# A change to a kernel

A Trainium2 kernel in raw Bass. Each change is traced through the code before it is run; then its result is given, and at the end why.

## The inputs

From the reference program:

~~~python
kernel_name = 'mk_prb_d1_jaxref_r8_a93fec'
_drawn_inputs = setup_inputs
def setup_inputs(seed: int=0):
    np.random.seed(seed)
    _w = jnp.asarray
    def _L0_attn_setup():
        import jax, jax.numpy as jnp
        import numpy as np
        import math
        FEATURE_DIM = 128
        NUM_HEADS = 16
        HEAD_SIZE = FEATURE_DIM // NUM_HEADS
        key = jax.random.key(seed)
        ks = jax.random.split(key, 5)
        B, T, C = (4, 256, FEATURE_DIM)
        scale = 1.0 / math.sqrt(C)
        x = jax.random.normal(ks[0], (B, T, C), dtype=jnp.float32)
        W_qkv = jax.random.uniform(ks[1], (3 * C, C), jnp.float32, -scale, scale)
        b_qkv = jax.random.uniform(ks[2], (3 * C,), jnp.float32, -scale, scale)
        W_out = jax.random.uniform(ks[3], (C, C), jnp.float32, -scale, scale)
        b_out = jax.random.uniform(ks[4], (C,), jnp.float32, -scale, scale)
        return {'x': x, 'W_qkv': W_qkv, 'b_qkv': b_qkv, 'W_out': W_out, 'b_out': b_out}
    _L0_attn_in = _L0_attn_setup()
    def _L0_ffn_setup():
        import jax, jax.numpy as jnp
        import numpy as np
        BLOCK = 16
        _GRID = jnp.array([0.0, 0.5, 1.0, 1.5, 2.0, 3.0, 4.0, 6.0], dtype=jnp.float32)
        _MID = jnp.array([0.25, 0.75, 1.25, 1.75, 2.5, 3.5, 5.0], dtype=jnp.float32)
        def fp4_quant_dequant(x):
            shape = x.shape
            xb = x.reshape(shape[:-1] + (shape[-1] // BLOCK, BLOCK))
            scale = jnp.max(jnp.abs(xb), axis=-1, keepdims=True) / 6.0
            scale = jnp.maximum(scale, jnp.float32(1e-12))
            xn = xb / scale
            idx = jnp.searchsorted(_MID, jnp.abs(xn))
            q = _GRID[idx] * jnp.sign(xn) * scale
            return q.reshape(shape)
        def fp4_linear(x, w):
            xq = fp4_quant_dequant(x)
            wq = fp4_quant_dequant(w)
            return jnp.einsum('bsk,nk->bsn', xq, wq)
        key = jax.random.key(seed)
        k1, k2, k3, k4 = jax.random.split(key, 4)
        H, I = (128, 352)
        x = jax.random.normal(k1, (4, 512, H), dtype=jnp.float32)
        w_gate = jax.random.normal(k2, (I, H), dtype=jnp.float32) * 0.02
        w_up = jax.random.normal(k3, (I, H), dtype=jnp.float32) * 0.02
        w_down = jax.random.normal(k4, (H, I), dtype=jnp.float32) * 0.02
        return {'x': x, 'w_gate': w_gate, 'w_up': w_up, 'w_down': w_down}
    _L0_ffn_in = _L0_ffn_setup()
    _d = {'L0_attn_x': _L0_attn_in['x'], 'L0_attn_W_qkv': _L0_attn_in['W_qkv'], 'L0_attn_b_qkv': _L0_attn_in['b_qkv'], 'L0_attn_W_out': _L0_attn_in['W_out'], 'L0_attn_b_out': _L0_attn_in['b_out'], 'L0_ffn_w_gate': _L0_ffn_in['w_gate'], 'L0_ffn_w_up': _L0_ffn_in['w_up'], 'L0_ffn_w_down': _L0_ffn_in['w_down']}
    _x0 = _d['L0_attn_x']
    _d['L0_attn_x'] = jax.random.normal(jax.random.fold_in(jax.random.key(seed), 1), (4, 1024, 128), dtype=_x0.dtype)
    del _x0
    return _d
def setup_inputs(seed=0):
    import zlib
    import numpy as np
    out = dict(_drawn_inputs(seed))
    spreads = {}
    factors = {'L0_attn_W_qkv': 3.095,
     'L0_ffn_w_gate': 5.652,
     'L0_ffn_w_up': 5.494,
     'L0_ffn_w_down': 5.517,
     'L0_attn_b_qkv': 3.08}
    for name, (base, spread) in spreads.items():
        noise = np.random.default_rng([zlib.crc32(name.encode()), seed]).standard_normal(out[name].shape)
        drawn = base * np.exp(spread * noise) if base else spread * noise
        out[name] = jnp.asarray(drawn.astype(out[name].dtype))
    for name, factor in factors.items():
        out[name] = (out[name] * factor).astype(out[name].dtype)
    return out
~~~

## The kernel

This version passes the check below. Parts that the changes do not touch are left out, as marked.

~~~python
from contextlib import ExitStack
import concourse.bass as bass
from concourse import mybir
F32 = mybir.dt.float32
BF16 = mybir.dt.bfloat16
I32 = mybir.dt.int32
ALU = mybir.AluOpType
ACT = mybir.ActivationFunctionType
AX_X = mybir.AxisListType.X
P = 128
B, T, C = 4, 1024, 128
H, HS = 16, 8
FF = 352
BLOCK = 16
TILES = B * T // P
BT = T // P
CT = 4
CW = CT * P
CHUNKS = TILES // CT
HG = 4
GB = H // HG
GROUPS = B * GB
FT = [(0, 128), (128, 128), (256, 96)]
EPS = 1e-5
SCALE = HS ** -0.5
QPART = [0, 0, 1, 1, 0, 2]
KPART = [0, 1, 0, 1, 2, 0]
NPAIR = len(QPART)
PARTS = 3
KROWS = NPAIR * HS
MROWS = 3
SROWS = KROWS + MROWS
HALF_Q = 16
ORDER = (1, 3, 0, 2)
STEPS = 2 * BT
LEAD = 12
LATE = STEPS - LEAD + 1
LATE_ORDER = (1, 0, 3, 2)
UNITS = {5: 1, 6: 1, 7: 1, 8: 2, 9: 2, 10: 1, 11: 1, 12: 1, 13: 1, 14: 1, 15: 1}
PSLOTS = 4
STACK_DMAS = 4
HB = CT * FF // BLOCK
WSTEPS, XSTEPS, HSTEPS = 9, 9, 7
FIRST_JOB, JOBS = 4, 4
ENTRIES = STEPS * HG + JOBS
def wait(eng, sem, value):
    if not (isinstance(value, int) and value <= 0):
        eng.wait_ge(sem, value)
def entry(s, j):
    return s * HG + j + max(0, min(s - FIRST_JOB, JOBS))
def build(nc, x, wqkv, bqk_in, bv_in, wout, bout, wgate, wup, wdown, out):
    x_t = x.rearrange("b (n p) c -> p (b n) c", p=P)
    out_t = out.rearrange("b (n p) c -> p (b n) c", p=P)
    stacks_dram = nc.dram_tensor("stacks_dram", (2, 2, 2 * GROUPS, KROWS, 2 * CW), BF16).ap()
    o_dram = nc.dram_tensor("o_dram", (GROUPS, P, T), F32).ap()
    rden_dram = nc.dram_tensor("rden_dram", (GROUPS, HG, T), F32).ap()
    rowmax_dram = nc.dram_tensor("rowmax_dram", (2, MROWS, 32, P), BF16).ap()
    with ExitStack() as ctx:
        def sb(name, shape, dt):
            return ctx.enter_context(nc.sbuf_tensor(name, shape, dt))
        def sem(name):
            return ctx.enter_context(nc.semaphore(name))
        bank = [ctx.enter_context(nc.psum_tensor(f"bank{i}", [P, 512], F32)) for i in range(3)]
        mxbank = [ctx.enter_context(nc.psum_tensor(f"mxbank{i}", [P, 1024], F32)) for i in range(2)]
        obank = ctx.enter_context(nc.psum_tensor("obank", [P, 512], F32))
# ... lines 66 to 73 left out
        def carve(of, n, m):
            room = rooms[of]
            at = room[1]
            room[1] += n * m
            assert room[1] <= room[0].shape[1]
            return room[0][:, at:at + n * m].rearrange("p (n m) -> p n m", n=n)
        x_all = sb("x_all", [P, TILES, C], F32)
# ... lines 81 to 93 left out
        spread = sb("spread", [P, P], F32)
        att = carve("h_all", 2, 512)
        arec = carve("h_all", 2, 512)
        res = carve("h_all", CHUNKS, CT * P)
        WN = 6 * P + FF
# ... lines 99 to 128 left out
        o_e = sb("o_e", [P, 2, 512], F32)
# ... lines 130 to 145 left out
        parts_out = [sem(f"parts_out{half}") for half in range(2)]
        gate_up_psum, silu_ready, gated = sem("gate_up_psum"), sem("silu_ready"), sem("gated")
        h_scales, h_scaled, h_binades, h_step = sem("h_scales"), sem("h_scaled"), sem("h_binades"), sem("h_step")
        hq_ready, bias_added, res_ready = sem("hq_ready"), sem("bias_added"), sem("res_ready")
        ones_in, vg_zero = sem("ones_in"), sem("vg_zero")
        stacks_in, max_psum, max_read, max_step = sem("stacks_in"), sem("max_psum"), sem("max_read"), sem("max_step")
        mxT_ready = sem("mxT_ready")
        mrow_ready, mrow_out, qrow_in = sem("mrow_ready"), sem("mrow_out"), sem("qrow_in")
        score_psum, probs_ready, pv_done, o_evac, vg_ready = sem("score_psum"), sem("probs_ready"), sem("pv_done"), sem("o_evac"), sem("vg_ready")
        o_out, den_in, rden_ready, rden_out = sem("o_out"), sem("den_in"), sem("rden_ready"), sem("rden_out")
        oT_in, att_ready, den_psum, proj_psum = [sem(f"oT_in{b}") for b in range(B)], sem("att_ready"), sem("den_psum"), sem("proj_psum")
        last_step, last_ready = sem("last_step"), sem("last_ready")
        out_ready, out_done = sem("out_ready"), sem("out_done")
        def ring(G, e):
            at = e - entry(LATE, 0)
            if G < GROUPS - 1 or at < 0:
                return bank[e % 3]
            if at % 4 == 3:
                return mxbank[1][:, 512:1024]
            return bank[(entry(LATE, 0) + at % 4) % 3]
        def order(G, s):
            return LATE_ORDER if G == GROUPS - 1 and s >= LATE else ORDER
        def blocks(ap):
            return ap.rearrange("p (n k) -> p n k", k=BLOCK)
        def block_scales(dve, src, n, scales, at, done):
            am, sc, r0, rs = (scales[:, i, 0:n] for i in range(4))
            nc.vector.tensor_reduce(am, blocks(src), AX_X, ALU.max, apply_absolute_value=True).then_inc(quant_step, 1)
            dve.wait_ge(quant_step, at + 1)
            nc.vector.tensor_scalar(sc, am, 1.0 / 6.0, 1e-12, ALU.mult, ALU.max).then_inc(quant_step, 1)
            dve.wait_ge(quant_step, at + 2)
            nc.vector.reciprocal(r0, sc).then_inc(quant_step, 1)
            dve.wait_ge(quant_step, at + 3)
            nc.vector.tensor_scalar(rs, r0, 1.0 - 2.0 ** -23, None, ALU.mult).then_inc(done, 1)
        def times_scale(engine, dst, src, scale, n):
            return engine.tensor_tensor(blocks(dst), blocks(src), scale.unsqueeze(2).to_broadcast([P, n, BLOCK]), ALU.mult)
        def binades(a, b):
            return nc.vector.tensor_scalar(b.bitcast(I32), a.bitcast(I32), 0x7F800000, None, ALU.bitwise_and)
        def round_offset(b):
            return nc.vector.tensor_scalar(b, b, 1.0, 1.5 * 2.0 ** 22, ALU.max, ALU.mult)
        def h_chunk(c):
            return h_all[:, bass.ds(c * (CT * FF), CT * FF)]
        block = ctx.enter_context(nc.Block())
        @block.sync
        def _(sp):
            Q = TILES // 4
            sp.dma_start(x_all[:, 0:Q, :], x_t[:, 0:Q, :]).then_inc(x_in[0], 16)
            sp.wait_ge(wpad_ok, 1)
            f2, rows2 = FT[2]
# ... lines 194 to 199 left out
            for i in range(1, 4):
                sp.dma_start(x_all[:, i * Q:(i + 1) * Q, :], x_t[:, i * Q:(i + 1) * Q, :]).then_inc(x_in[1], 16)
            sp.dma_start(wqkvT[:, :, :], wqkv).then_inc(b_in, 16)
            sp.dma_start(bqk[:, :], bqk_in).then_inc(b_in, 16)
# ... lines 204 to 215 left out
            def store_parts(b, half):
                c = b * 2 + half
                for qk, order in enumerate((QPART, KPART)):
                    sp.wait_ge(part3, c * 2 + qk + 1)
                    for j, part in enumerate(order):
                        dst = stacks_dram[qk, half, b * (2 * GB):(b + 1) * (2 * GB), HS * j:HS * (j + 1), :]
                        sp.dma_start(dst, qk_p[:, half, qk, part, :]).then_inc(parts_out[half], 16)
            def load_stacks(G, par):
                for p in range(2):
                    for qk, dst in enumerate((qst, kst)):
                        sp.dma_start(dst[64 * p:64 * p + KROWS, par, :, :, :],
                                     stacks_dram[qk, :, G * 2 + p, :, :].rearrange("h r t -> r h t")).then_inc(stacks_in, 16)
            def max_rows(G, half, par):
                u = G * 2 + half
                sp.wait_ge(mrow_ready, u + 1)
                for j in range(MROWS):
                    dst = rowmax_dram[half, j, :, :].rearrange("n (a t) -> a n t", a=4)
                    sp.dma_start(dst, mrow[:, half, j, :]).then_inc(mrow_out, 16)
                sp.wait_ge(mrow_out, (u + 1) * (MROWS * 16))
                for p in range(2):
                    src = rowmax_dram[half, :, 8 * p:8 * p + 8, :].rearrange("j n t -> j (n t)")
                    sp.dma_start(qst[64 * p + KROWS:64 * p + SROWS, par, half, :, :], src).then_inc(qrow_in, 16)
            def store_sums(G, half):
                sp.wait_ge(o_evac, G * 2 + half + 1)
                sp.dma_start(o_dram[G, :, half * 512:(half + 1) * 512], o_e[:, half, :]).then_inc(o_out, 16)
            def flat(dram, G):
                return dram[G, :, :].rearrange("h (a t) -> (h a) t", t=HG * T // P)
            def load_dens(G, par):
                wait(sp, o_out, (G + 1) * 32)
                src = o_dram[G, HS:P:32, :].rearrange("h (a t) -> h a t", t=HG * T // P)
                sp.dma_start(den[:, par, :], src).then_inc(den_in, 16)
            def store_rdens(G, par):
                sp.wait_ge(rden_ready, G + 1)
                sp.dma_start(flat(rden_dram, G), rden[:, par, :]).then_inc(rden_out, 16)
            def load_batch(b, groups=GB):
                heads, these = groups * HG, slice(b * GB, b * GB + groups)
                src = o_dram[these, :, :].rearrange("g (k r) t -> (g k) r t", r=32)[:, 0:HS, :]
                sp.dma_start(oT[0:heads * HS, b, :], src).then_inc(oT_in[b], 16)
                rd = rden_dram[these, :, :].rearrange("g h t -> (g h) t")
                sp.dma_start(rdenT[0:heads * HS, b, :], rd.unsqueeze(1).to_broadcast([heads, HS, T])).then_inc(oT_in[b], 16)
            def store_result(c):
                sp.wait_ge(out_ready, c + 1)
                sp.dma_start(out_t[:, c * CT:(c + 1) * CT, :],
                             res[:, c, :].rearrange("p (n c) -> p n c", n=CT)).then_inc(out_done, 16)
            def group(G, par, first, last):
                if not last:
                    wait(sp, score_psum, G * ENTRIES)
                    load_stacks(G + 1, 1 - par)
                if not first:
                    store_sums(G - 1, 1)
                if last:
                    sp.wait_ge(rden_out, (GROUPS - GB) * 16)
                    sp.wait_ge(hq_ready, CHUNKS)
                    load_batch(B - 2)
                    load_dens(G - 1, 1 - par)
                max_rows(G, 1, par)
                if not first and not last:
                    load_dens(G - 1, 1 - par)
                if G % GB == GB - 1 and GB < G < GROUPS - 1:
                    b = G // GB - 1
                    sp.wait_ge(rden_out, (b + 1) * (GB * 16))
                    load_batch(b)
                if not last:
                    store_sums(G, 0)
                if not first:
                    store_rdens(G - 1, 1 - par)
                if not last:
                    max_rows(G + 1, 0, 1 - par)
# ... lines 284 to 292 left out
                sp.wait_ge(parts_out[half], B * (2 * NPAIR * 16))
            max_rows(0, 0, 0)
            group(0, 0, True, False)
            for G in range(1, GROUPS):
                group(G, G % 2, False, G == GROUPS - 1)
            sp.wait_ge(rden_out, (GROUPS - 1) * 16)
            load_batch(B - 1, GB - 1)
            for c in range(CHUNKS):
                store_result(c)
            sp.wait_ge(out_done, 16 * CHUNKS)
        @block.gpsimd
        def _(pool):
            nc.gpsimd.memset(w_nat[:, 0:6 * P], 1.0).then_inc(wpad_ok, 1)
            nc.gpsimd.memset(ident[:, :], 0.0).then_inc(ident_z, 1)
            pool.wait_ge(ident_z, 1)
            nc.gpsimd.affine_select(out=ident[:, :], in_=ident[:, :], compare_op=ALU.not_equal, fill=1.0,
                                    base=0, pattern=[[-1, P]], channel_multiplier=1).then_inc(ident_ok, 1)
            nc.gpsimd.memset(v_all[:, :, :, :, HS:HS + 1], 1.0)
            nc.gpsimd.memset(minus_ones[:, :], -1.0)
# ... lines 312 to 320 left out
            def scale_h(c):
                pool.wait_ge(h_scales, c + 1)
                wait(pool, hq_ready, c)
                times_scale(nc.gpsimd, h_a, h_chunk(c), amax_h[:, 3, :], HB).then_inc(h_scaled, 1)
            def round_h(c):
                pool.wait_ge(h_binades, c + 1)
                nc.gpsimd.tensor_tensor(h_a, h_a, h_b, ALU.add).then_inc(h_step, 1)
                pool.wait_ge(h_step, c * 2 + 1)
                nc.gpsimd.tensor_tensor(h_a, h_a, h_b, ALU.subtract).then_inc(h_step, 1)
            def restore_h(c):
                pool.wait_ge(h_step, c * 2 + 2)
                times_scale(nc.gpsimd, hq[:, :, :].rearrange("p n f -> p (n f)"), h_a, amax_h[:, 1, :],
                            HB).then_inc(hq_ready, 1)
            down, downs = slice(6 * P, WN), slice(6 * P // BLOCK, WN // BLOCK)
            def scale_down():
                pool.wait_ge(gated, CHUNKS * CT)
                times_scale(nc.gpsimd, w_a[:, down], w_nat[:, down], amax_w[:, 3, downs], FF // BLOCK).then_inc(w_scaled, 1)
            def round_down():
                pool.wait_ge(w_binades, 1)
                nc.gpsimd.tensor_tensor(w_a[:, down], w_a[:, down], w_b[:, down], ALU.add).then_inc(w_rounded, 1)
                pool.wait_ge(w_rounded, 1)
                nc.gpsimd.tensor_tensor(w_a[:, down], w_a[:, down], w_b[:, down], ALU.subtract).then_inc(w_rounded, 1)
                pool.wait_ge(w_rounded, 2)
                times_scale(nc.gpsimd, w_nat[:, down], w_a[:, down], amax_w[:, 1, downs], FF // BLOCK).then_inc(wd_ready, 1)
            def add_bias(G):
                if G == 0:
                    pool.wait_ge(bias_folded, 1)
                xs = x_all[:, G * 2:G * 2 + 2, :]
                nc.gpsimd.tensor_tensor(xs, xs, bout_b[:, :].unsqueeze(1).to_broadcast([P, 2, P]),
                                        ALU.add).then_inc(bias_added, 1)
            def add_ffn(G):
                pool.wait_ge(probs_ready, G * ENTRIES + entry(FIRST_JOB + JOBS - 1, HG) + 1)
                pool.wait_ge(bias_added, G + 1)
                xs, k = x_all[:, G * 2:G * 2 + 2, :], G % 2 * 2
                nc.gpsimd.tensor_tensor(xs, xs, ffn[:, k:k + 2, :], ALU.add).then_inc(res_ready, 1)
            def group_values(G, par):
                wait(pool, pv_done, (G - 1) * STEPS)
                nc.gpsimd.tensor_copy(v_g[:, par, :, :, 0:HS + 1], v_all[:, G, :, :, :]).then_inc(vg_ready, 1)
# ... lines 359 to 372 left out
            def group(G, par, last):
                if not last:
                    group_values(G + 1, 1 - par)
                max_parts(G, 1)
                add_bias(G)
                if G % 2 == 0 and G < GROUPS - 2:
                    scale_h(G // 2 + 1)
                if G % 2 == 1 and not last:
                    round_h(G // 2 + 1)
                add_ffn(G)
                if not last:
                    max_parts(G + 1, 0)
                if G % 2 == 1 and not last:
                    restore_h(G // 2 + 1)
# ... lines 387 to 398 left out
        def _(dve):
            def statistics(i):
                for k in range(8):
                    s = nc.vector.bn_stats(stats[:, i * 8 + k, :], x_all[:, i * 8 + k, :])
                s.then_inc(stat_step, 1)
# ... lines 404 to 458 left out
            def down_offset():
                down = slice(6 * P, WN)
                dve.wait_ge(w_scaled, 1)
                binades(w_a[:, down], w_b[:, down]).then_inc(wd_binades, 1)
                dve.wait_ge(wd_binades, 1)
                round_offset(w_b[:, down]).then_inc(w_binades, 1)
            def scales_x(c):
                dve.wait_ge(xn_ready, c + 1)
                block_scales(dve, xn[:, c % 2, :], CW // BLOCK, amax, WSTEPS + c * XSTEPS, quant_step)
            xa, xb = q_tmp[:, 0, :], q_tmp[:, 1, :]
            def offset_x(c):
                at = WSTEPS + c * XSTEPS
                dve.wait_ge(quant_step, at + 4)
                times_scale(nc.vector, xa, xn[:, c % 2, :], amax[:, 3, :], CW // BLOCK).then_inc(quant_step, 1)
                dve.wait_ge(quant_step, at + 5)
                binades(xa, xb).then_inc(quant_step, 1)
                dve.wait_ge(quant_step, at + 6)
                round_offset(xb).then_inc(quant_step, 1)
            def round_x(c):
                at = WSTEPS + c * XSTEPS
                dve.wait_ge(quant_step, at + 7)
                nc.vector.tensor_tensor(xa, xa, xb, ALU.add).then_inc(quant_step, 1)
                dve.wait_ge(quant_step, at + 8)
                nc.vector.tensor_tensor(xa, xa, xb, ALU.subtract).then_inc(quant_step, 1)
            def restore_x(c):
                dve.wait_ge(quant_step, WSTEPS + (c + 1) * XSTEPS)
                wait(dve, xqT_psum, c - 1)
                times_scale(nc.vector, xq[:, c % 2, :], xa, amax[:, 1, :], CW // BLOCK).then_inc(xq_ready, 1)
            def remainders(c):
                for qk in range(2):
                    dve.wait_ge(part1, c * 2 + qk + 1)
                    nc.vector.scalar_tensor_tensor(out=qk_r[:, qk, :], in0=(bank[1], obank)[qk][:, :],
                                                   scalar=bqk[:, qk:qk + 1], in1=qk_p[:, c % 2, qk, 0, :],
                                                   op0=ALU.add, op1=ALU.subtract).then_inc(rem1, 1)
            def third_parts(c):
                for qk in range(2):
                    dve.wait_ge(part2, c * 2 + qk + 1)
                    nc.vector.tensor_tensor(qk_p[:, c % 2, qk, 2, :], qk_r[:, qk, :], qk_p[:, c % 2, qk, 1, :],
                                            ALU.subtract).then_inc(part3, 1)
            def gate(c, k):
                at = (c * CT + k) * FF
                dve.wait_ge(silu_ready, c * CT + k + 1)
                nc.vector.tensor_tensor(h_all[:, at:at + FF], silu[:, k, :], mxbank[k % 2][:, 512:512 + FF],
                                        ALU.mult).then_inc(gated, 1)
            HALF = CT * FF // 2
            def h_steps(c):
                return WSTEPS + CHUNKS * XSTEPS + c * HSTEPS
            def amax_part(c, n):
                wait(dve, hq_ready, c)
                src = h_all[:, c * 2 * HALF + n * HALF:c * 2 * HALF + (n + 1) * HALF]
                nc.vector.tensor_reduce(amax_h[:, 0, n * (HB // 2):(n + 1) * (HB // 2)], blocks(src), AX_X, ALU.max,
                                        apply_absolute_value=True).then_inc(quant_step, 1)
            def scale_and_inverse(c):
                am, sc, r0 = (amax_h[:, i, :] for i in range(3))
                dve.wait_ge(quant_step, h_steps(c) + 2)
                nc.vector.tensor_scalar(sc, am, 1.0 / 6.0, 1e-12, ALU.mult, ALU.max).then_inc(quant_step, 1)
                dve.wait_ge(quant_step, h_steps(c) + 3)
                nc.vector.reciprocal(r0, sc).then_inc(quant_step, 1)
            def shrink_inverse(c):
                dve.wait_ge(quant_step, h_steps(c) + 4)
                nc.vector.tensor_scalar(amax_h[:, 3, :], amax_h[:, 2, :], 1.0 - 2.0 ** -23, None,
                                        ALU.mult).then_inc(h_scales, 1)
            def binades_part(c, n):
                dve.wait_ge(h_scaled, c + 1)
                these = slice(n * HALF, (n + 1) * HALF)
                binades(h_a[:, these], h_b[:, these]).then_inc(quant_step, 1)
            def offset_part(c, n):
                dve.wait_ge(quant_step, h_steps(c) + 6 + n)
                these = slice(n * HALF, (n + 1) * HALF)
                s = round_offset(h_b[:, these])
                s.then_inc(quant_step if n == 0 else h_binades, 1)
# ... lines 530 to 572 left out
            def maxima(G, half, lo, hi):
                for n in range(lo, hi):
                    col = (n % 2) * 8 + (n // 2 % 2) * 4 + n // 4
                    dve.wait_ge(max_psum, G * 32 + half * 16 + n + 1)
                    nc.vector.tensor_reduce(mx[:, half, col:col + 1], mxbank[n % 2][:, :], AX_X,
                                            ALU.max).then_inc(max_read, 1)
            def turn_maxima(G, half):
                u = G * 2 + half
                dve.wait_ge(max_read, u * 16 + 16)
                wait(dve, mrow_ready, u - 1)
                nc.vector.transpose(mxT[:, half, :], mx[:, half, :]).then_inc(mxT_ready, 1)
            def reciprocals(G, par):
                dve.wait_ge(den_in, (G + 1) * 16)
                nc.vector.reciprocal(rden[:, par, :], den[:, par, :]).then_inc(rden_ready, 1)
            def group(G, par, first, last):
                maxima(G, 1, 2 * (LEAD - BT), 16)
                turn_maxima(G, 1)
                if last:
                    reciprocals(G - 1, 1 - par)
                if not last:
                    for i in range(4):
                        maxima(G + 1, 0, 2 * i, 2 * i + 1)
                        if G < GROUPS - 2:
                            rounding_share(G, i)
                        maxima(G + 1, 0, 2 * i + 1, 2 * i + 2)
                    maxima(G + 1, 0, 8, 16)
                    if not first:
                        reciprocals(G - 1, 1 - par)
                    turn_maxima(G + 1, 0)
                    maxima(G + 1, 1, 0, 2 * (LEAD - BT))
# ... lines 603 to 608 left out
            dve.wait_ge(bias_psum, 1)
            nc.vector.tensor_tensor(bout_b[:, :], obank[:, 0:P], bout_b[:, :], ALU.add).then_inc(bias_folded, 1)
            maxima(0, 1, 0, 2 * (LEAD - BT))
            for G in range(GROUPS):
                group(G, G % 2, G == 0, G == GROUPS - 1)
            def normalise(b, rows):
                dve.wait_ge(oT_in[b], 32)
                for half in range(2):
                    tok = slice(half * 512, (half + 1) * 512)
                    nc.vector.tensor_tensor(oT[0:rows, b, tok], oT[0:rows, b, tok], rdenT[0:rows, b, tok],
                                            ALU.mult).then_inc(att_ready, 1)
            def normalise_last(half, n):
                tok = slice(n * 256, (n + 1) * 256)
                if n == 0:
                    dve.wait_ge(den_psum, half + 1)
                nc.vector.reciprocal(arec[:, half, tok], mxbank[half][:, 512 + n * 256:512 + (n + 1) * 256]).then_inc(last_step, 1)
                dve.wait_ge(last_step, half * 2 + n + 1)
                nc.vector.tensor_tensor(att[:, half, tok], o_e[:, half, tok], arec[:, half, tok],
                                        ALU.mult).then_inc(last_ready, 1)
            def add_residual(c):
                dve.wait_ge(proj_psum, (c + 1) * CT)
                dve.wait_ge(res_ready, 2 * (c + 1))
                nc.vector.tensor_tensor(res[:, c, :].rearrange("p (n c) -> p n c", n=CT),
                                        mxbank[c % 2][:, 0:512].rearrange("p (n c) -> p n c", n=CT),
                                        x_all[:, c * CT:(c + 1) * CT, :], ALU.add).then_inc(out_ready, 1)
            for b in range(B - 2):
                normalise(b, P)
            for c in range(CHUNKS - 2):
                if c == 2:
                    normalise(B - 2, P)
                if c == CHUNKS - 4:
# ... lines 640 to 648 left out
        def _(act):
            def weights_turned():
                for i in range(6):
                    act.wait_ge(wt_ready, i + 1)
                    f0, rows = FT[i % 3]
                    nc.scalar.activation(wguT[:, i // 3, f0:f0 + rows], mxbank[i % 2][:, 0:rows], ACT.Copy).then_inc(wt_copied, 1)
            def down_turned():
                act.wait_ge(wt_ready, 7)
                for i, (f0, rows) in enumerate(FT):
                    m = nc.scalar.activation(wdT[0:rows, i, :], obank[0:rows, (i + 1) * P:(i + 2) * P], ACT.Copy)
                m.then_inc(wt_copied, 1)
            def deviations(tiles, n):
                act.wait_ge(var_ready, n + 1)
                nc.scalar.activation(std[:, tiles], varE[:, tiles], ACT.Sqrt).then_inc(std_ready, 1)
            def normalised(c):
                act.wait_ge(rstd_ready, 1 if c < 2 else 2)
                wait(act, xnT_psum, c - 1)
                wait(act, xq_ready, c - 1)
                for k in range(CT):
                    t = c * CT + k
                    m = nc.scalar.activation(xn[:, c % 2, k * P:(k + 1) * P], x_all[:, t, :], ACT.Identity,
                                             bias=rstd[:, 4, t:t + 1], scale=rstd[:, 3, t:t + 1])
                m.then_inc(xn_ready, 1)
            def xn_turned(c):
                act.wait_ge(xnT_psum, c + 1)
                wait(act, v_psum, (c - 1) * CT)
                nc.scalar.activation(xnT[:, c % 2, :], bank[0][:, :], ACT.Copy).then_inc(xnT_ready, 1)
            def first_parts(c):
                for qk in range(2):
                    act.wait_ge(qk_psum, c * 2 + qk + 1)
                    wait(act, parts_out[c % 2], c // 2 * (2 * NPAIR * 16))
                    nc.scalar.activation(qk_p[:, c % 2, qk, 0, :], (bank[1], obank)[qk][:, :], ACT.Identity,
                                         bias=bqk[:, qk:qk + 1]).then_inc(part1, 1)
            def values(c):
                b, half = c // 2, c % 2
                act.wait_ge(v_psum, (c + 1) * CT)
                dst = v_all[:, b * GB:(b + 1) * GB, half * CT:(half + 1) * CT, :, 0:HS]
                src = bank[2][:, :].rearrange("p (k g h d) -> p g k h d", g=GB, h=HG, d=HS)
                nc.scalar.activation(dst, src, ACT.Copy).then_inc(v_ready, 1)
            def second_part(c, qk):
                act.wait_ge(rem1, c * 2 + qk + 1)
                nc.scalar.activation(qk_p[:, c % 2, qk, 1, :], qk_r[:, qk, :], ACT.Copy).then_inc(part2, 1)
            def xq_turned(c):
                act.wait_ge(xqT_psum, c + 1)
                wait(act, gate_up_psum, (c - 1) * CT)
                nc.scalar.activation(xqT[:, c % 2, :], bank[2][:, :], ACT.Copy).then_inc(xqT_ready, 1)
            def gate(c, k):
                act.wait_ge(gate_up_psum, c * CT + k + 1)
                wait(act, gated, (c - 1) * CT + k + 1)
                nc.scalar.activation(silu[:, k, :], mxbank[k % 2][:, 0:FF], ACT.Silu).then_inc(silu_ready, 1)
# ... lines 699 to 726 left out
            def exps(G, s):
                for j in range(HG):
                    e = entry(s, j)
                    act.wait_ge(score_psum, G * ENTRIES + (e + 1))
                    if j == 0:
                        wait(act, pv_done, G * STEPS + s - PSLOTS + 1)
                    nc.scalar.activation(probs[:, slot(G, s), order(G, s)[j], :], ring(G, e)[:, :], ACT.Exp,
                                         scale=SCALE).then_inc(probs_ready, 1)
            def ffn_job(G, par, s):
                e, n = entry(s, HG), s - FIRST_JOB
                act.wait_ge(score_psum, G * ENTRIES + (e + 1))
                if n % 2 == 0:
                    nc.scalar.activation(hqT, ring(G, e)[:, 0:3 * P], ACT.Copy).then_inc(probs_ready, 1)
                else:
                    nc.scalar.activation(ffn[:, 2 * par + n // 2, :], ring(G, e)[:, 0:P],
                                         ACT.Copy).then_inc(probs_ready, 1)
            def evacuate(G, half):
                act.wait_ge(pv_done, G * STEPS + (half + 1) * BT)
                wait(act, o_out, (G * 2 + (half if not isinstance(G, int) or G < GROUPS - 1 else 0)) * 16)
                nc.scalar.activation(o_e[:, half, :], obank[:, :], ACT.Copy).then_inc(o_evac, 1)
            def group(G, par, first, last):
                for s in range(STEPS):
                    exps(G, s)
                    if s == 0 and not first:
                        evacuate(G - 1, 1)
                    if s == BT:
                        evacuate(G, 0)
                    if FIRST_JOB <= s < FIRST_JOB + JOBS:
                        ffn_job(G, par, s)
                if last:
                    evacuate(G, 1)
            down_turned()
            group(0, 0, True, False)
            for G in range(1, GROUPS):
                group(G, G % 2, False, G == GROUPS - 1)
        @block.tensor
        def _(pe):
            pe.wait_ge(ident_ok, 1)
            def turn_weights():
                pe.wait_ge(wq_ready, 1)
                for i in range(6):
                    wait(pe, wt_copied, i - 1)
                    rows = FT[i % 3][1]
                    nc.tensor.transpose(mxbank[i % 2][:, 0:rows], w_nat[0:rows, i * P:(i + 1) * P],
                                        ident[0:rows, 0:rows]).then_inc(wt_ready, 1)
                pe.wait_ge(wt_copied, 6)
            def turn_down():
                pe.wait_ge(wd_ready, 1)
                pe.wait_ge(bias_folded, 1)
                for i, (f0, rows) in enumerate(FT):
                    m = nc.tensor.transpose(obank[0:rows, (i + 1) * P:(i + 2) * P],
                                            w_nat[:, 6 * P + f0:6 * P + f0 + rows], ident[:, :])
                m.then_inc(wt_ready, 1)
            def turn_xn(c):
                pe.wait_ge(xn_ready, c + 1)
                wait(pe, xnT_ready, c)
                for k in range(CT):
                    m = nc.tensor.transpose(bank[0][:, k * P:(k + 1) * P], xn[:, c % 2, k * P:(k + 1) * P], ident[:, :])
                m.then_inc(xnT_psum, 1)
            def qkv(c):
                pe.wait_ge(xnT_ready, c + 1)
                for qk in range(2):
                    wait(pe, rem1, (c - 1) * 2 + qk + 1)
                    nc.tensor.matmul((bank[1], obank)[qk][:, :], wqkvT[:, qk, :], xnT[:, c % 2, :],
                                     start=True, stop=True).then_inc(qk_psum, 1)
                wait(pe, xqT_ready, c)
                for k in range(CT):
                    nc.tensor.matmul(bank[2][:, k * P:(k + 1) * P], xnT[:, c % 2, k * P:(k + 1) * P],
                                     wqkvT[:, 2, :], start=True, stop=True).then_inc(v_psum, 1)
            def turn_xq(c):
                pe.wait_ge(xq_ready, c + 1)
                pe.wait_ge(v_ready, c + 1)
                for k in range(CT):
                    m = nc.tensor.transpose(bank[2][:, k * P:(k + 1) * P], xq[:, c % 2, k * P:(k + 1) * P], ident[:, :])
                m.then_inc(xqT_psum, 1)
            def gate_up(c, tiles):
                pe.wait_ge(xqT_ready, c + 1)
                for k in tiles:
                    wait(pe, gated, c * CT + k - 1)
                    nc.tensor.matmul(mxbank[k % 2][:, 0:FF], xqT[:, c % 2, k * P:(k + 1) * P], wguT[:, 0, 0:FF],
                                     start=True, stop=True)
                    nc.tensor.matmul(mxbank[k % 2][:, 512:512 + FF], xqT[:, c % 2, k * P:(k + 1) * P],
                                     wguT[:, 1, 0:FF], start=True, stop=True).then_inc(gate_up_psum, 1)
# ... lines 810 to 821 left out
            def fold_bias():
                pe.wait_ge(bv_spread, 1)
                pe.wait_ge(wout_in, 16 * (1 + HG))
                pe.wait_ge(rem1, 2 * CHUNKS)
                nc.tensor.matmul(obank[:, 0:P], bv_b[:, :], woutT[:, :], start=True, stop=True).then_inc(bias_psum, 1)
            fold_bias()
            def row_scores(G, par, half, step, parts=range(4)):
                for part in parts:
                    n, s = 2 * step + part // 2, part % 2
                    p, i, t = n % 2, n // 2 % 2, n // 4
                    if s == 0:
                        wait(pe, max_read, G * 32 + half * 16 + n - 1)
                    m = nc.tensor.matmul(mxbank[n % 2][:, s * 512:(s + 1) * 512],
                                         qst[64 * p:64 * p + KROWS, par, half, i, t * P:(t + 1) * P],
                                         kst[64 * p:64 * p + KROWS, par, s, i, :], start=True, stop=True)
                    if s == 1:
                        m.then_inc(max_psum, 1)
            def maxima_step(G, par, s, last, parts):
                if s < STEPS - LEAD:
                    row_scores(G, par, 1, s + LEAD - BT, parts)
                elif not last:
                    if s == STEPS - LEAD and parts[0] == 0:
                        pe.wait_ge(stacks_in, (G + 2) * (16 * STACK_DMAS))
                    k = s - (STEPS - LEAD)
                    row_scores(G + 1, 1 - par, k // BT, k % BT, parts)
            def ring_wait(G, e):
                at = e - entry(LATE, 0)
                if G == GROUPS - 1 and at == 3:
                    pe.wait_ge(max_read, GROUPS * 32)
                elif G == GROUPS - 1 and at > 3:
                    pe.wait_ge(probs_ready, G * ENTRIES + e - 3)
                else:
                    wait(pe, probs_ready, G * ENTRIES + (e - (1, 1, 4)[e] if e < 3 else e - 2))
            def scores(G, par, s, js):
                half, st = s // BT, s % BT
                for j in js:
                    e = entry(s, j)
                    ring_wait(G, e)
                    p, i = order(G, s)[j] % 2, order(G, s)[j] // 2
                    nc.tensor.matmul(ring(G, e)[:, :],
                                     kst[64 * p:64 * p + SROWS, par, st // CT, i, st % CT * P:(st % CT + 1) * P],
                                     qst[64 * p:64 * p + SROWS, par, half, i, :],
                                     start=True, stop=True).then_inc(score_psum, 1)
            def ffn_job(G, par, s, chunks):
                e, n = entry(s, HG), s - FIRST_JOB
                dst = ring(G, e)
                if n == 0:
                    pe.wait_ge(hq_ready, chunks)
                ring_wait(G, e)
                for j, (f0, rows) in enumerate(FT):
                    if n % 2 == 0:
                        m = nc.tensor.transpose(dst[0:rows, j * P:(j + 1) * P],
                                                hq[:, 2 * par + n // 2, f0:f0 + rows], ident[:, :])
                    else:
                        m = nc.tensor.matmul(dst[:, 0:P], hqT[0:rows, j * P:(j + 1) * P], wdT[0:rows, j, :],
                                             start=(j == 0), stop=(j == 2))
                m.then_inc(score_psum, 1)
            def weigh(G, par, s, part, whole=False):
                half, st = s // BT, s % BT
                if part == 0:
                    if s == 0:
                        pe.wait_ge(vg_ready, G + 1)
                    if G == 0 and s == 0:
                        pe.wait_ge(wt_copied, 7)
                    if st == 0:
                        wait(pe, o_evac, G * 2 + half)
                    pe.wait_ge(probs_ready, G * ENTRIES + (entry(s, HG - 1) + 1))
                cols = slice(0, 512) if whole else slice(part * 256, (part + 1) * 256)
                for k in range(HG):
                    m = nc.tensor.matmul(obank[32 * k:32 * k + 32, cols], v_g[:, par, st, k, :],
                                         probs[:, slot(G, s), k, cols], start=(st == 0 and part == 0),
                                         stop=(st == BT - 1), skip_group_check=True)
                if part == 1 or whole:
                    m.then_inc(pv_done, 1)
            def spread_denominators(half):
                pe.wait_ge(spread_ok, 1)
                pe.wait_ge(o_evac, 2 * (GROUPS - 1) + half + 1)
                nc.tensor.matmul(mxbank[half][:, 512:1024], spread[:, :], o_e[:, half, :],
                                 start=True, stop=True).then_inc(den_psum, 1)
            def project(c, tiles=range(CT)):
                b, half = c // 2, c % 2
                last = b == B - 1
                rows = (GB - 1) * HG * HS if last else P
                if tiles[0] == 0:
                    pe.wait_ge(wout_in, 16 * (1 + HG))
                    pe.wait_ge(att_ready, c + 1)
                    if c < 2:
                        pe.wait_ge(max_read, GROUPS * 32)
                    else:
                        pe.wait_ge(out_ready, c - 1)
                for k in tiles:
                    at = half * 512 + k * P
                    dst = mxbank[half][:, k * P:(k + 1) * P]
                    m = nc.tensor.matmul(dst, oT[0:rows, b, at:at + P], woutT[0:rows, :], start=True, stop=not last)
                    if last:
                        if k % 2 == 0:
                            pe.wait_ge(last_ready, half * 2 + k // 2 + 1)
                        m = nc.tensor.matmul(dst, att[:, half, k * P:(k + 1) * P], wout_last[:, :], start=False, stop=True)
                    m.then_inc(proj_psum, 1)
            def project_units(s):
                done = sum(UNITS[t] for t in UNITS if t < s)
                for u in range(done, done + UNITS[s]):
                    project(u // 2, (u % 2 * 2, u % 2 * 2 + 1))
            def late_step(G, par, s):
                if s == BT + 2:
                    spread_denominators(0)
                scores(G, par, s, (0, 1))
                if s % BT == 1:
                    scores(G, par, s, (2, 3))
                    project_units(s)
                    weigh(G, par, s - 1, 0, whole=True)
                else:
                    weigh(G, par, s - 1, 0, whole=True)
                    scores(G, par, s, (2, 3))
                    project_units(s)
            def group(G, par, first, last, chunks):
                for s in range(STEPS):
                    if s % BT == 0:
                        pe.wait_ge(qrow_in, (G * 2 + s // BT + 1) * 32)
                    if last and s >= LATE:
                        late_step(G, par, s)
                    for part in range(0 if last and s >= LATE else 2):
                        for k in (2 * part, 2 * part + 1):
                            maxima_step(G, par, s, last, (k,))
                            scores(G, par, s, (k,))
                        if s % BT == 1:
                            for piece in range(2 * part):
                                weigh(G, par, s - 1, piece)
                        elif s > 0:
                            weigh(G, par, s - 1, part)
                        elif not first:
                            weigh(G - 1, 1 - par, STEPS - 1, part)
                    if FIRST_JOB <= s < FIRST_JOB + JOBS:
                        ffn_job(G, par, s, chunks)
                if last:
                    weigh(G, par, STEPS - 1, 0, whole=True)
                    project(CHUNKS - 2, (2, 3))
            pe.wait_ge(stacks_in, 16 * STACK_DMAS)
            for k in range(LEAD):
                for part in range(4):
                    if k == 0 and part % 2 == 0:
                        pe.wait_ge(gated, CHUNKS * CT - 1 + part // 2)
                    row_scores(0, 0, k // BT, k % BT, (part,))
            turn_down()
            pe.wait_ge(ones_in, 64)
# ... lines 967 to 971 left out
def slot(G, s):
    return s % PSLOTS
def kernel(**inputs):
# ... lines 975 to 980 left out
    def by_parity(v):
        return v.reshape(GB, 2, 2, HS, -1).transpose(0, 2, 3, 1, 4).reshape(P, -1)
# ... lines 983 to 994 left out
    aps = [nc.dram_tensor(f"in_{n}", v.shape, mybir.dt.from_np(v.dtype), kind="ExternalInput").ap() for n, v in arrays.items()]
    aps.append(nc.dram_tensor("out_y", (B, T, C), F32, kind="ExternalOutput").ap())
# ... lines 997 to 1000 left out
~~~

## The check

Each version is built for the chip and then run in the instruction-level simulator with its race detector on. The run must end, and the outputs must be finite and agree with the reference within bounds. A version can fail by a data race, a semaphore race, a deadlock, NaN or inf, wrong values, a read of memory that it has not written, or a refusal by the build. The simulator fills memory that was never written with NaN and refuses most reads of bytes that still belong to an earlier tile. The race detector takes semaphore waits and drains, with what follows from them, as order. Queue order serves between TensorE's matmuls and transposes, except in the row-tile case below; on another engine it does not order a compute instruction's write after an earlier compute instruction's read, whatever the distance. It also counts as data races, when nothing orders them, two engines on one PSUM bank and 32-partition quadrant, reads included; two matmuls from different row tiles of one tiling mode into one bank and quadrant; and two Pool instructions in which different Q7 cores both read or both write the same 16 partitions, the cores being counted from each operand's start partition. A wait on an engine's compute instruction covers its earlier compute instructions. Most reads of SBUF or PSUM bytes last written under another tensor's name are refused, padding included.

## Change 1, to the kernel above

~~~diff
--- before.py
+++ after.py
@@ -152,6 +152,7 @@
         mxT_ready = sem("mxT_ready")
         mrow_ready, mrow_out, qrow_in = sem("mrow_ready"), sem("mrow_out"), sem("qrow_in")
         score_psum, probs_ready, pv_done, o_evac, vg_ready = sem("score_psum"), sem("probs_ready"), sem("pv_done"), sem("o_evac"), sem("vg_ready")
+        tail_evac = sem("tail_evac")
         o_out, den_in, rden_ready, rden_out = sem("o_out"), sem("den_in"), sem("rden_ready"), sem("rden_out")
         oT_in, att_ready, den_psum, proj_psum = [sem(f"oT_in{b}") for b in range(B)], sem("att_ready"), sem("den_psum"), sem("proj_psum")
         last_step, last_ready = sem("last_step"), sem("last_ready")
@@ -163,6 +164,14 @@
             if at % 4 == 3:
                 return mxbank[1][:, 512:1024]
             return bank[(entry(LATE, 0) + at % 4) % 3]
+        def dens(half, n):
+            if half == 0:
+                return mxbank[0][:, 512 + n * 256:512 + (n + 1) * 256]
+            return (bank[0][:, 0:256], bank[1][:, 0:256])[n]
+        def last_proj(lo, hi):
+            if lo < 2:
+                return mxbank[1][:, lo * P:hi * P]
+            return bank[2][:, (lo - 2) * P:(hi - 2) * P]
         def order(G, s):
             return LATE_ORDER if G == GROUPS - 1 and s >= LATE else ORDER
         def blocks(ap):
@@ -254,6 +263,12 @@
                 rd = rden_dram[these, :, :].rearrange("g h t -> (g h) t")
                 sp.dma_start(rdenT[0:heads * HS, b, :], rd.unsqueeze(1).to_broadcast([heads, HS, T])).then_inc(oT_in[b], 16)
             def store_result(c):
+                if c == CHUNKS - 1:
+                    for n in range(2):
+                        sp.wait_ge(out_ready, c + n + 1)
+                        sp.dma_start(out_t[:, c * CT + 2 * n:c * CT + 2 * n + 2, :],
+                                     res[:, c, n * 2 * P:(n + 1) * 2 * P].rearrange("p (n c) -> p n c", n=2)).then_inc(out_done, 16)
+                    return
                 sp.wait_ge(out_ready, c + 1)
                 sp.dma_start(out_t[:, c * CT:(c + 1) * CT, :],
                              res[:, c, :].rearrange("p (n c) -> p n c", n=CT)).then_inc(out_done, 16)
@@ -299,7 +314,7 @@
             load_batch(B - 1, GB - 1)
             for c in range(CHUNKS):
                 store_result(c)
-            sp.wait_ge(out_done, 16 * CHUNKS)
+            sp.wait_ge(out_done, 16 * (CHUNKS + 1))
         @block.gpsimd
         def _(pool):
             nc.gpsimd.memset(w_nat[:, 0:6 * P], 1.0).then_inc(wpad_ok, 1)
@@ -619,15 +634,21 @@
                                             ALU.mult).then_inc(att_ready, 1)
             def normalise_last(half, n):
                 tok = slice(n * 256, (n + 1) * 256)
-                if n == 0:
-                    dve.wait_ge(den_psum, half + 1)
-                nc.vector.reciprocal(arec[:, half, tok], mxbank[half][:, 512 + n * 256:512 + (n + 1) * 256]).then_inc(last_step, 1)
+                dve.wait_ge(den_psum, 1 + half * (n + 1))
+                nc.vector.reciprocal(arec[:, half, tok], dens(half, n)).then_inc(last_step, 1)
                 dve.wait_ge(last_step, half * 2 + n + 1)
                 nc.vector.tensor_tensor(att[:, half, tok], o_e[:, half, tok], arec[:, half, tok],
                                         ALU.mult).then_inc(last_ready, 1)
             def add_residual(c):
+                dve.wait_ge(res_ready, 2 * (c + 1))
+                if c == CHUNKS - 1:
+                    for n in range(2):
+                        dve.wait_ge(proj_psum, c * CT + 2 * (n + 1))
+                        nc.vector.tensor_tensor(res[:, c, n * 2 * P:(n + 1) * 2 * P].rearrange("p (n c) -> p n c", n=2),
+                                                last_proj(2 * n, 2 * n + 2).rearrange("p (n c) -> p n c", n=2),
+                                                x_all[:, c * CT + 2 * n:c * CT + 2 * n + 2, :], ALU.add).then_inc(out_ready, 1)
+                    return
                 dve.wait_ge(proj_psum, (c + 1) * CT)
-                dve.wait_ge(res_ready, 2 * (c + 1))
                 nc.vector.tensor_tensor(res[:, c, :].rearrange("p (n c) -> p n c", n=CT),
                                         mxbank[c % 2][:, 0:512].rearrange("p (n c) -> p n c", n=CT),
                                         x_all[:, c * CT:(c + 1) * CT, :], ALU.add).then_inc(out_ready, 1)
@@ -749,12 +770,16 @@
                     exps(G, s)
                     if s == 0 and not first:
                         evacuate(G - 1, 1)
-                    if s == BT:
+                    if s == (BT + 1 if last else BT):
                         evacuate(G, 0)
                     if FIRST_JOB <= s < FIRST_JOB + JOBS:
                         ffn_job(G, par, s)
                 if last:
-                    evacuate(G, 1)
+                    wait(act, o_out, 2 * G * 16)
+                    act.wait_ge(pv_done, GROUPS * STEPS)
+                    for n in range(2):
+                        cols = slice(n * 256, (n + 1) * 256)
+                        nc.scalar.activation(o_e[:, 1, cols], obank[:, cols], ACT.Copy).then_inc(tail_evac, 1)
             down_turned()
             group(0, 0, True, False)
             for G in range(1, GROUPS):
@@ -895,9 +920,15 @@
                     m.then_inc(pv_done, 1)
             def spread_denominators(half):
                 pe.wait_ge(spread_ok, 1)
-                pe.wait_ge(o_evac, 2 * (GROUPS - 1) + half + 1)
-                nc.tensor.matmul(mxbank[half][:, 512:1024], spread[:, :], o_e[:, half, :],
-                                 start=True, stop=True).then_inc(den_psum, 1)
+                if half == 0:
+                    pe.wait_ge(o_evac, 2 * (GROUPS - 1) + 1)
+                    nc.tensor.matmul(mxbank[0][:, 512:1024], spread[:, :], o_e[:, 0, :],
+                                     start=True, stop=True).then_inc(den_psum, 1)
+                    return
+                for n in range(2):
+                    pe.wait_ge(tail_evac, n + 1)
+                    nc.tensor.matmul(dens(1, n), spread[:, :], o_e[:, 1, n * 256:(n + 1) * 256],
+                                     start=True, stop=True).then_inc(den_psum, 1)
             def project(c, tiles=range(CT)):
                 b, half = c // 2, c % 2
                 last = b == B - 1
@@ -911,7 +942,7 @@
                         pe.wait_ge(out_ready, c - 1)
                 for k in tiles:
                     at = half * 512 + k * P
-                    dst = mxbank[half][:, k * P:(k + 1) * P]
+                    dst = last_proj(k, k + 1) if c == CHUNKS - 1 else mxbank[half][:, k * P:(k + 1) * P]
                     m = nc.tensor.matmul(dst, oT[0:rows, b, at:at + P], woutT[0:rows, :], start=True, stop=not last)
                     if last:
                         if k % 2 == 0:
@@ -923,17 +954,22 @@
                 for u in range(done, done + UNITS[s]):
                     project(u // 2, (u % 2 * 2, u % 2 * 2 + 1))
             def late_step(G, par, s):
-                if s == BT + 2:
+                if s == BT + 3:
                     spread_denominators(0)
                 scores(G, par, s, (0, 1))
-                if s % BT == 1:
+                if s == LATE:
                     scores(G, par, s, (2, 3))
                     project_units(s)
-                    weigh(G, par, s - 1, 0, whole=True)
-                else:
-                    weigh(G, par, s - 1, 0, whole=True)
+                elif s % BT == 2:
                     scores(G, par, s, (2, 3))
                     project_units(s)
+                    weigh(G, par, s - 2, 0, whole=True)
+                else:
+                    weigh(G, par, s - 2, 0, whole=True)
+                    scores(G, par, s, (2, 3))
+                    project_units(s)
+                if s == STEPS - 1:
+                    weigh(G, par, s - 1, 0, whole=True)
             def group(G, par, first, last, chunks):
                 for s in range(STEPS):
                     if s % BT == 0:
~~~

### Trace

1. Hunks in order.
 - New semaphore `tail_evac`.
 - New helpers: `dens` (mxbank[0] upper half; bank[0] and bank[1] cols 0:256) and `last_proj` (mxbank[1] cols 0:256; bank[2] cols 0:256).
 - `store_result(7)` becomes two DMAs, waiting on `out_ready`. The final wait becomes `16 * (CHUNKS + 1)`.
 - `normalise_last`: `den_psum` threshold `1 + half * (n + 1)`, source `dens`.
 - `add_residual`: the `res_ready` wait comes first, and chunk 7 is split in two.
 - ACT: in the last group `evacuate(G, 0)` moves to s = 9. The final evacuation is two 256-column copies on `tail_evac`.
 - PE: `spread_denominators(1)` is two matmuls. `project` for chunk 7 uses `last_proj`. In `late_step`, weigh lags by 2 and the first spread runs at s = 11.

2. Constants. GB = 4, GROUPS = 16, last G = 15, BT = 8, STEPS = 16, LATE = 5, CHUNKS = 8, ENTRIES = 68. `entry(5,0)` = 21 and `entry(15,3)` = 67. The late ring by (e − 21) % 4 is bank[0], bank[1], bank[2], mxbank[1] upper. Entries 65, 66 and 67 have at = 44, 45, 46, so they use bank[0], bank[1], bank[2]; 64 uses mxbank[1] upper.

3. Is every step weighed exactly once? At s = 4 the ordinary path does weigh(3). s = 5 weighs nothing. s = 6 does 4, s = 7 does 5, s = 8 does 6, s = 9 does 7 and s = 10 does 8, up to s = 15 doing 13 and then 14. The group end does 15. Order is ascending with no gap, so `pv_done` ends at 256.

4. Do four probability slots survive a lag of two? `exps` at s waits for `pv_done` ≥ G·16 + s − 3, which is weigh(s − 4) complete, and that is the slot's previous reader. weigh(s − 4) is issued at PE step s − 2, before the scores of step s. For s = 7 the count 4 comes from s = 4; for s = 8, count 5 comes from weigh(4) at s = 6; for s = 12, count 9 comes from weigh(8) at s = 10. Each weigh also waits for `probs_ready` through `entry(s, 3)` of its own step. Slot reuse holds and no cycle appears here.

5. Does the ring still progress? For at > 3, `ring_wait` asks for `probs_ready` ≥ G·68 + e − 3, that is, entry e − 4 evacuated. At s = 10, entry 47 needs 43 = `entry(9,3)`. Those exps need `pv_done` G·16 + 6, met by weigh(5) at s = 7. The FFN jobs at s = 5, 6, 7 keep their entry numbers and waits.

6. The half change of obank. On ACT, after `exps(15, 9)`, `evacuate(G, 0)` waits for `pv_done` 240 + 8. weigh(7) is issued at PE s = 9 by the else branch, between scores (0,1) and (2,3), and needs only exps of step 7. PE s = 10 issues all scores, then weigh(8), whose `st == 0` branch waits for `o_evac` ≥ 31. The count is 30 after `evacuate(14, 1)` and 31 after this one. Scores of s = 10 need exps of 9 only, which precede the evacuation on ACT. So weigh(8) cannot overwrite obank before the copy, and neither engine blocks the other.

7. First spread at s = 11: waits `o_evac` ≥ 31, already met, and writes mxbank[0] cols 512:1024. Earlier maxima readers of that bank are covered by project's `pe.wait_ge(max_read, GROUPS * 32)` at s = 5. Could delaying it starve DVE? Units run 0 at s = 5, 1, 2, then 3 and 4 at s = 8, 5 and 6 at s = 9, 7 at s = 10, 8 at s = 11. Chunk 3 at s = 9 needs `out_ready` 2; chunk 4 at s = 11 needs 3, chunk 5 at s = 13 needs 4, chunk 6 at s = 15 needs 5. The body under `if c == CHUNKS - 4` is partly unseen; if `normalise_last(0, …)` sits there, before residual 4, it needs `den_psum` 1, which PE gives without `out_ready` above 2. No cycle from the printed waits.

8. Tail evacuation. `wait(act, o_out, 2 * G * 16)` is 480, all 30 stores of earlier groups, so o_e[:, 1] is no longer being read by DMA. `pv_done` ≥ 256 covers weigh(15). The two copies read obank, which no printed instruction writes afterwards. Does anything wait for an `o_evac` of 32? `store_sums` on the last group is only half 1 of G − 1 (30), weigh needs at most 31, spread 31. No printed waiter remains.

9. Second spread. n = 0 waits `tail_evac` 1 and writes bank[0]; n = 1 waits 2 and writes bank[1]. Previous readers are the exps of entries 65 and 66. weigh(15) waited for `probs_ready` 15·68 + 68 on PE, so all exps are complete. The call itself lies in left-out lines. `den_psum` becomes 1, 2, 3; DVE asks for 1, 1, 2, 3. Its reads of o_e[:, 1, tok] follow through PE's wait on `tail_evac`. Reading bank[0] while PE writes bank[1] uses different banks.

10. Chunk 7 projection. k = 0, 1 go to mxbank[1] 0:256, whose last reader is residual 5; `out_ready` ≥ 6 covers it. k = 2, 3 go to bank[2], whose entry 67 was read by an exp already waited for. DVE waits for `proj_psum` 30, then reads mxbank[1] while PE may be writing bank[2]; then 32. Each projection group starts with `start=True` after the earlier group in its bank has finished, so cleared written bits hurt nothing: the Trainium skill's PSUM page says `first_mm` clears bits, not data. Both halves of mxbank[1] are separate 2 KiB banks. The operands are fp32, read by DVE with one PSUM input.

11. Results. `out_ready` reaches 7 after chunk 6, then 8 and 9. SP waits for 8 and 9, and slices `n * 2 * P` of `res` match tiles 28 + 2n of x_all and out_t. `out_done` totals 7·16 + 2·16 = 144 = 16·9. Moving the `res_ready` wait first: residual c needs `add_ffn` of group 2c + 1. Only chunk 7 needs G = 15, released by entry 35, independent of residuals.

12. Unseen lines hold the calls in the last DVE part and after `pe.wait_ge(ones_in, 64)`; the diff leaves them alone and the new counters follow the same call order. The riskiest new access is the spread matmul into bank[0] and bank[1] after exps have used them; weigh's `probs_ready` wait closes it. obank at the half change is closed by `wait(pe, o_evac, G * 2 + half)`. No fault was found, so the forecast is that the run completes with correct values.

Verdict before the run: it passes the check (chance of passing: 90 in 100).

### Result

The version passed the check. It also gave the right result on a Trainium2 chip.

## Why change 1 passed

A near version failed with a data race:

~~~text
PsumBankConflict: PSUM bank conflict (core 0): DVE READ(mxbank0) and the earlier PE WRITE(mxbank0) both use PSUM bank 4, partitions 0-31, and nothing orders them: the earlier instruction is PE instruction #4396 and engine DVE is only synchronized with PE instructions through #4395.
Prior Instruction I-12165 :  PE Matmult out=[dt.float32@mxbank0_set+768:[[1024, 128], [1, 256]]] in=[dt.float32@o_e_set+256:[[1024, 128], [1, 256]], dt.float32@spread_set:[[128, 128], [1, 128]]] start_tensor_calc=True stop_tensor_calc=True tile_size=(128, 128) tile_position=(0, 0)  update:S[den_psum]++1
[cut]
~~~

From that version to this one (the hunks that bear on the fault; 2 others are left out):

~~~diff
--- before.py
+++ after.py
@@ -169,4 +169,8 @@
                 return mxbank[0][:, 512 + n * 256:512 + (n + 1) * 256]
             return (bank[0][:, 0:256], bank[1][:, 0:256])[n]
+        def last_proj(lo, hi):
+            if lo < 2:
+                return mxbank[1][:, lo * P:hi * P]
+            return bank[2][:, (lo - 2) * P:(hi - 2) * P]
         def order(G, s):
             return LATE_ORDER if G == GROUPS - 1 and s >= LATE else ORDER
@@ -631,5 +635,5 @@
             def normalise_last(half, n):
                 tok = slice(n * 256, (n + 1) * 256)
-                dve.wait_ge(den_psum, half * 2 + n + 1)
+                dve.wait_ge(den_psum, 1 + half * (n + 1))
                 nc.vector.reciprocal(arec[:, half, tok], dens(half, n)).then_inc(last_step, 1)
                 dve.wait_ge(last_step, half * 2 + n + 1)
@@ -642,5 +646,5 @@
                         dve.wait_ge(proj_psum, c * CT + 2 * (n + 1))
                         nc.vector.tensor_tensor(res[:, c, n * 2 * P:(n + 1) * 2 * P].rearrange("p (n c) -> p n c", n=2),
-                                                mxbank[1][:, n * 2 * P:(n + 1) * 2 * P].rearrange("p (n c) -> p n c", n=2),
+                                                last_proj(2 * n, 2 * n + 2).rearrange("p (n c) -> p n c", n=2),
                                                 x_all[:, c * CT + 2 * n:c * CT + 2 * n + 2, :], ALU.add).then_inc(out_ready, 1)
                     return
@@ -773,9 +777,6 @@
                 if last:
                     wait(act, o_out, 2 * G * 16)
+                    act.wait_ge(pv_done, GROUPS * STEPS)
                     for n in range(2):
-                        if n == 0:
-                            act.wait_ge(pv_first, 1)
-                        else:
-                            act.wait_ge(pv_done, GROUPS * STEPS)
                         cols = slice(n * 256, (n + 1) * 256)
                         nc.scalar.activation(o_e[:, 1, cols], obank[:, cols], ACT.Copy).then_inc(tail_evac, 1)
@@ -918,14 +919,14 @@
                 if part == 1 or whole:
                     m.then_inc(pv_done, 1)
-                elif G == GROUPS - 1 and s == STEPS - 1:
-                    m.then_inc(pv_first, 1)
             def spread_denominators(half):
                 pe.wait_ge(spread_ok, 1)
                 if half == 0:
                     pe.wait_ge(o_evac, 2 * (GROUPS - 1) + 1)
+                    nc.tensor.matmul(mxbank[0][:, 512:1024], spread[:, :], o_e[:, 0, :],
+                                     start=True, stop=True).then_inc(den_psum, 1)
+                    return
                 for n in range(2):
-                    if half == 1:
-                        pe.wait_ge(tail_evac, n + 1)
-                    nc.tensor.matmul(dens(half, n), spread[:, :], o_e[:, half, n * 256:(n + 1) * 256],
+                    pe.wait_ge(tail_evac, n + 1)
+                    nc.tensor.matmul(dens(1, n), spread[:, :], o_e[:, 1, n * 256:(n + 1) * 256],
                                      start=True, stop=True).then_inc(den_psum, 1)
             def project(c, tiles=range(CT)):
@@ -942,5 +943,5 @@
                 for k in tiles:
                     at = half * 512 + k * P
-                    dst = mxbank[half][:, k * P:(k + 1) * P]
+                    dst = last_proj(k, k + 1) if c == CHUNKS - 1 else mxbank[half][:, k * P:(k + 1) * P]
                     m = nc.tensor.matmul(dst, oT[0:rows, b, at:at + P], woutT[0:rows, :], start=True, stop=not last)
                     if last:
~~~

The easiest break is a handoff by halves inside one PSUM bank. The near version wrote half 0's denominators with two matmuls, both into `mxbank[0][:, 512 + n * 256:...]`, and DVE waited for `half * 2 + n + 1`. At `den_psum` 1 DVE could read while PE still wrote the second piece. The message shows this: I-12165 writes `mxbank0_set+768`, and DVE is synchronized only through PE #4395 while the write is #4396. The DVE read is likely the n = 0 reciprocal; its operand is cut.

The passing version writes columns 512:1024 with one matmul, so `1 + half * (n + 1)` gives 1 for both half 0 reads and covers the whole write. Half 1 still hands over early, at counts 2 and 3, but in different banks: `(bank[0][:, 0:256], bank[1][:, 0:256])[n]`.

The same hazard is kept out in two more places. `last_proj` puts tiles 2 and 3 of chunk 7 in bank[2] while DVE may read mxbank[1]. `act.wait_ge(pv_done, GROUPS * STEPS)` holds both obank copies until the last weigh is done; with `pv_first`, ACT could likely have read while PE wrote the other columns. Those two faults have no message of their own.

The rule is that no two engines may use one bank and quadrant at the same time. It is in the check, the message and the Trainium skill's PSUM page, and that page adds that disjoint columns do not help. The near version's chip behaviour is not run.

The trace in hindsight. The forecast was right. Step 9 decided most of it: half 1 goes to bank[0] and bank[1], with DVE thresholds 1, 1, 2, 3. Step 10 closes chunk 7 (counts 30 and 32, mxbank[1] then bank[2]), and step 8 closes obank with `pv_done` ≥ 256. One gap remains: no step says that half 0's single matmul is what keeps DVE off mxbank[0] during a write, and step 12 ranks bank reuse after the exps as riskiest. Steps 7, 9 and 12 rested partly on left-out call sites; the passing run settles, for the simulator, that these order correctly, and the separate chip run gave the right result.

To carry over. When a PSUM result is split so that another engine can start on its first part, check that the part still being written lies in a different bank or quadrant; disjoint columns and a per-part semaphore count are not enough.
